# A change to a kernel

A Trainium2 kernel in Tile for eight cores. Each change is traced through the code before it is run; then its result is given, and at the end why.

## The inputs

From the reference program:

~~~python
kernel_name = 'mk_seq_postln_d1_jaxref_r8_5f2724'
_drawn_inputs = setup_float32
def setup_float32(seed: int=0):
    np.random.seed(seed)
    _w = jnp.asarray
    def _L0_attn_setup():
        import jax, jax.numpy as jnp
        import numpy as np
        D_MODEL = 128
        N_HEADS = 16
        HEAD_DIM = D_MODEL // N_HEADS
        key = jax.random.key(0)
        ks = jax.random.split(key, 5)
        x = jax.random.normal(ks[0], (2, 256, D_MODEL), dtype=jnp.float32)
        s_in = 1.0 / np.sqrt(D_MODEL)
        qkv_w = jax.random.uniform(ks[1], (3 * D_MODEL, D_MODEL), jnp.float32, -s_in, s_in)
        qkv_b = jax.random.uniform(ks[2], (3 * D_MODEL,), jnp.float32, -s_in, s_in)
        out_w = jax.random.uniform(ks[3], (D_MODEL, D_MODEL), jnp.float32, -s_in, s_in)
        out_b = jax.random.uniform(ks[4], (D_MODEL,), jnp.float32, -s_in, s_in)
        return {'x': x, 'qkv_w': qkv_w, 'qkv_b': qkv_b, 'out_w': out_w, 'out_b': out_b}
    _L0_attn_in = _L0_attn_setup()
    def _L0_ffn_setup():
        import jax, jax.numpy as jnp
        import numpy as np
        E = 8
        TOPK = 2
        def _moe_forward(x, Wg, W1, W2, W3):
            B, S, D = x.shape
            xt = x.reshape(-1, D)
            T = xt.shape[0]
            logits = xt @ Wg.T
            scores = jax.nn.softmax(logits, axis=-1)
            w, idx = jax.lax.top_k(scores, TOPK)
            w = w / (w.sum(axis=-1, keepdims=True) + 1e-20)
            cw = jnp.zeros((T, E), xt.dtype).at[jnp.arange(T)[:, None], idx].add(w)
            h = jax.nn.silu(jnp.einsum('td,ehd->teh', xt, W1)) * jnp.einsum('td,ehd->teh', xt, W3)
            out = jnp.einsum('teh,edh->ted', h, W2)
            y = jnp.einsum('te,ted->td', cw, out)
            return y.reshape(B, S, D)
        key = jax.random.key(0)
        k0, k1, k2, k3, k4 = jax.random.split(key, 5)
        B, S, D, H = (1, 256, 128, 352)
        scale = 0.02
        x = jax.random.normal(k0, (B, S, D), jnp.float32)
        Wg = jax.random.normal(k1, (E, D), jnp.float32) * scale
        W1 = jax.random.normal(k2, (E, H, D), jnp.float32) * scale
        W2 = jax.random.normal(k3, (E, D, H), jnp.float32) * scale
        W3 = jax.random.normal(k4, (E, H, D), jnp.float32) * scale
        return {'x': x, 'Wg': Wg, 'W1': W1, 'W2': W2, 'W3': W3}
    _L0_ffn_in = _L0_ffn_setup()
    _d = {'L0_attn_x': _L0_attn_in['x'], 'L0_attn_qkv_w': _L0_attn_in['qkv_w'], 'L0_attn_qkv_b': _L0_attn_in['qkv_b'], 'L0_attn_out_w': _L0_attn_in['out_w'], 'L0_attn_out_b': _L0_attn_in['out_b'], 'L0_ffn_Wg': _L0_ffn_in['Wg'], 'L0_ffn_W1': _L0_ffn_in['W1'], 'L0_ffn_W2': _L0_ffn_in['W2'], 'L0_ffn_W3': _L0_ffn_in['W3']}
    _x0 = _d['L0_attn_x']
    _d['L0_attn_x'] = jax.random.normal(jax.random.fold_in(jax.random.key(0), 1), (32, 256, 128), dtype=_x0.dtype)
    del _x0
    return _d
def setup_float32(seed=0):
    import zlib
    import numpy as np
    out = dict(_drawn_inputs(seed))
    spreads = {}
    factors = {'L0_ffn_Wg': 8.0, 'L0_ffn_W1': 8.0, 'L0_ffn_W2': 8.0, 'L0_ffn_W3': 8.0}
    for name, (base, spread) in spreads.items():
        noise = np.random.default_rng([zlib.crc32(name.encode()), seed]).standard_normal(out[name].shape)
        drawn = base * np.exp(spread * noise) if base else spread * noise
        out[name] = jnp.asarray(drawn.astype(out[name].dtype))
    for name, factor in factors.items():
        out[name] = (out[name] * factor).astype(out[name].dtype)
    return out
def setup_inputs():
    return {k: jnp.asarray(v).astype(jnp.bfloat16) for k, v in setup_float32(0).items()}
~~~

## The kernel

This version passes the check below. Lines that stand in the diff are not repeated here, as marked.

~~~python
import numpy as np
import ml_dtypes
import concourse.bass as bass
from concourse import mybir
from contextlib import ExitStack
F32 = mybir.dt.float32
BF = mybir.dt.bfloat16
I32 = mybir.dt.int32
U32 = mybir.dt.uint32
ACT = mybir.ActivationFunctionType
ALU = mybir.AluOpType
AX = mybir.AxisListType
ET = mybir.EngineType
NB = 4
S = 256
T = NB * S
D = 128
H = 16
E = 8
HID = 352
NF = E * HID // 128
SCALE = 1.0 / float(np.sqrt(8.0))
SAFE = 60.0
EPS = 1e-5
def input_shard_spec():
    return {"L0_attn_x": (("core_a", "core_b", "hbm"), None, None)}
def _consts():
    p = np.arange(128)
    cf = np.zeros((128, 48), np.float32)
    for j in range(4):
        cf[:, j] = (p % 32) // 8 == j
        cf[:, 4 + j] = ((p % 32) // 8 == (j + 1) % 4) & (p % 8 == 0)
    cf[:, 8] = EPS
# ... lines 34 to 39 stand in the diff
    neg = np.where(p[None, :] > p[:, None], np.float32(-3e38), np.float32(0)).astype(np.float32)
    return cf, cb.astype(ml_dtypes.bfloat16), neg
def kernel(tc, ins, outs):
    nc = tc.nc
    with ExitStack() as es:
        _body(tc, nc, es, ins, outs[0])
def _body(tc, nc, es, ins, out):
    x = ins["L0_attn_x"][:, :, :].flatten_outer_dims()
    cf_np, cb_np, neg_np = _consts()
    cf_d = nc.inline_tensor(cf_np, name="cf_d")
    cb_d = nc.inline_tensor(cb_np, name="cb_d")
# ... lines 51 to 206 stand in the diff
        ix = wk.tile([128, 2, 8], U32, name="ix")
        for t in range(2):
# ... lines 209 to 225 stand in the diff
        nc.vector.tensor_tensor(out=ex[:], in0=ex[:], in1=mk[:], op=ALU.mult)
        nc.vector.tensor_tensor(out=ex[:], in0=ex[:], in1=sm[:].to_broadcast([128, 2, 8]), op=ALU.mult)
        s2 = wk.tile([128, 2, 1], F32, name="s2")
# ... lines 229 to 289 stand in the diff
        return [(0, 128)]
    if cut == 32:
        return [(0, 32), (32, 32), (64, 64)]
    if cut == 64:
        return [(0, 64), (64, 64)]
    return [(0, 64), (64, 32), (96, 32)]
def _true_max(tc, nc, big, misc, Qp, Kp, neg, ident):
    with tc.tile_pool(name="tm", bufs=2) as tm:
        for b in range(NB):
            for t in range(2):
                q0 = b * S + t * 128
                n = 128 * (t + 1)
                mp = tm.tile([128, 4, 128], BF, name="mp")
                nc.vector.memset(mp[:], 0.0)
                for j in range(4):
                    for gg in range(2):
                        Sp = big()
                        for i in range(2):
                            rg = slice(32 * (gg * 2 + i), 32 * (gg * 2 + i) + 32)
# ... lines 309 to 316 stand in the diff
                            r = 32 * (gg * 2 + i) + 8 * ((j + 1) % 4)
                            nc.vector.tensor_scalar(out=mp[:, j, r:r + 1], in0=mx[:, i, :], scalar1=-1.0, scalar2=None, op0=ALU.mult)
                for j in range(4):
                    pm = misc([128, 128])
                    nc.tensor.matmul(pm[:], lhsT=mp[:, j, :], rhs=ident, start=True, stop=True)
                    nc.vector.tensor_tensor(out=Qp[:, j, q0:q0 + 128], in0=pm[:], in1=Qp[:, j, q0:q0 + 128], op=ALU.add)
~~~

## The check

Each version is built for the chip and then run in the instruction-level simulator with its race detector on. The run must end, and the outputs must be finite and agree with the reference within bounds. A version can fail by a data race, a semaphore race, a deadlock, NaN or inf, wrong values, a read of memory that it has not written, or a refusal by the build. The simulator fills memory that was never written with NaN and refuses most reads of bytes that still belong to an earlier tile. Tile gives a tile its slot at its first write; tiles of one tag take their slots in the order in which the code first writes them, while other ready work may be reordered; a deadlock over slots is found when the kernel is built. The race detector takes semaphore waits and drains, with what follows from them, as order. Queue order serves between TensorE's matmuls and transposes, except in the row-tile case below; on another engine it does not order a compute instruction's write after an earlier compute instruction's read, whatever the distance. It also counts as data races, when nothing orders them, two engines on one PSUM bank and 32-partition quadrant, reads included; two matmuls from different row tiles of one tiling mode into one bank and quadrant; and two Pool instructions in which different Q7 cores both read or both write the same 16 partitions, the cores being counted from each operand's start partition. A wait on an engine's compute instruction covers its earlier compute instructions. Most reads of SBUF or PSUM bytes last written under another tensor's name are refused, padding included.

## Change 1, to the kernel above

~~~diff
--- before.py
+++ after.py
@@ -34,6 +34,8 @@
     cf[:, 16:32] = (p[:, None] // 8 == np.arange(16)[None, :])
     cf[:, 32:40] = np.arange(8)[None, :]
     cf[:, 40:48] = np.arange(8)[None, :]
+    cf[:, 9] = -0.5
+    cf[:, 10] = -0.5
     cb = np.zeros((128, 256), np.float32)
     cb[:, :128] = np.eye(128)
     cb[:, 128:] = np.eye(128) - 1.0 / 128
@@ -51,156 +53,227 @@
     neg_d = nc.inline_tensor(neg_np, name="neg_d")
     sb = es.enter_context(tc.tile_pool(name="sb", bufs=1))
     wk = es.enter_context(tc.tile_pool(name="wk", bufs=2))
-    ps = es.enter_context(tc.tile_pool(name="ps", bufs=3, space=bass.MemoryType.PSUM))
+    mp_ = es.enter_context(tc.tile_pool(name="psm", bufs=2, space=bass.MemoryType.PSUM))
+    bigA = tc.tile_pool(name="psa", bufs=2, space=bass.MemoryType.PSUM)
+    pa = bigA.__enter__()
     def big():
-        return ps.tile([128, 2, 512], F32, name="big", tag="big", bufs=3)
+        return pa.tile([128, 3, 512], F32, name="big", tag="big", bufs=2)
     def misc(shape, dt=F32):
-        return ps.tile(shape, dt, name="misc", tag="misc", bufs=2)
+        return mp_.tile(shape, dt, name="misc", tag="misc", bufs=2)
     xT = sb.tile([128, T], BF, name="xT")
     nc.sync.dma_start_transpose(xT[:, None, :], x)
-    qkvT = sb.tile([128, 3 * D], BF, name="qkvT")
-    nc.sync.dma_start_transpose(qkvT[:, None, :], ins["L0_attn_qkv_w"][:, :])
-    cf = sb.tile([128, 48], F32, name="cf")
-    nc.scalar.dma_start(out=cf[:], in_=cf_d[:, :])
-    bqkv = sb.tile([128, 3], BF, name="bqkv")
-    nc.scalar.dma_start(out=bqkv[:], in_=ins["L0_attn_qkv_b"][:].rearrange("(c p) -> p c", p=128))
     cb = sb.tile([128, 256], BF, name="cb")
     nc.scalar.dma_start(out=cb[:], in_=cb_d[:, :])
+    qkvn = sb.tile([128, 3, 128], BF, name="qkvn")
+    nc.scalar.dma_start(out=qkvn[:], in_=ins["L0_attn_qkv_w"][:, :].rearrange("(c p) d -> p c d", p=128))
+    cf = sb.tile([128, 48], F32, name="cf")
+    nc.gpsimd.dma_start(out=cf[:], in_=cf_d[:, :])
+    bqkv = sb.tile([128, 3], BF, name="bqkv")
+    nc.gpsimd.dma_start(out=bqkv[:], in_=ins["L0_attn_qkv_b"][:].rearrange("(c p) -> p c", p=128))
     wo = sb.tile([128, 128], BF, name="wo")
-    nc.scalar.dma_start(out=wo[:], in_=ins["L0_attn_out_w"][:, :])
+    nc.gpsimd.dma_start(out=wo[:], in_=ins["L0_attn_out_w"][:, :])
     wg = sb.tile([8, 128], BF, name="wg")
-    nc.scalar.dma_start(out=wg[:], in_=ins["L0_ffn_Wg"][:, :])
+    nc.gpsimd.dma_start(out=wg[:], in_=ins["L0_ffn_Wg"][:, :])
     bo = sb.tile([128, 1], BF, name="bo")
-    nc.scalar.dma_start(out=bo[:], in_=ins["L0_attn_out_b"][:].rearrange("(p c) -> p c", c=1))
+    nc.gpsimd.dma_start(out=bo[:], in_=ins["L0_attn_out_b"][:].rearrange("(p c) -> p c", c=1))
     w1t = sb.tile([128, E * HID], BF, name="w1t")
     nc.sync.dma_start_transpose(w1t[:, None, :], ins["L0_ffn_W1"][:, :, :].flatten_outer_dims())
     w3t = sb.tile([128, E * HID], BF, name="w3t")
     nc.sync.dma_start_transpose(w3t[:, None, :], ins["L0_ffn_W3"][:, :, :].flatten_outer_dims())
     w2n = sb.tile([128, E, HID], BF, name="w2n")
-    nc.scalar.dma_start(out=w2n[:], in_=ins["L0_ffn_W2"][:, :, :].rearrange("e d h -> d e h"))
+    nc.sync.dma_start(out=w2n[:], in_=ins["L0_ffn_W2"][:, :, :].rearrange("e d h -> d e h"))
     w2t = sb.tile([128, NF, 128], BF, name="w2t")
     nc.sync.dma_start_transpose(w2t[:], w2n[:].rearrange("d e h -> d (e h)"))
     neg = sb.tile([128, 128], F32, name="neg")
-    nc.scalar.dma_start(out=neg[:], in_=neg_d[:, :])
+    nc.sync.dma_start(out=neg[:], in_=neg_d[:, :])
     ident = cb[:, 0:128]
-    Vaug = sb.tile([128, 2 * NB, H, 9], BF, name="Vaug")
-    nc.gpsimd.memset(Vaug[:], 1.0)
+    warm = sb.tile([1, 8], F32, name="warm")
+    nc.vector.memset(warm[:], 0.0)
+    nc.scalar.activation(warm[:], warm[:], ACT.Exp)
     ones1 = sb.tile([1, 128], BF, name="ones1")
-    nc.gpsimd.memset(ones1[:], 1.0)
-    QT = sb.tile([128, T], BF, name="QT")
-    KT = sb.tile([128, T], BF, name="KT")
+    nc.vector.memset(ones1[:], 1.0)
+    VV = sb.tile([128, 4 * NB, 8, 18], BF, name="VV")
+    nc.gpsimd.memset(VV[:], 0.0)
+    nc.gpsimd.memset(VV[0:64, :, :, 8:9], 1.0)
+    nc.gpsimd.memset(VV[64:128, :, :, 17:18], 1.0)
+    mask = sb.tile([128, 64], BF, name="mask")
+    nc.gpsimd.memset(mask[:], 3e38)
+    nc.gpsimd.affine_select(out=mask[0:64, :], in_=mask[0:64, :], pattern=[[1, 64]], base=0, channel_multiplier=-1, compare_op=ALU.is_ge, fill=0.0)
+    nc.gpsimd.affine_select(out=mask[64:128, :], in_=mask[64:128, :], pattern=[[1, 64]], base=0, channel_multiplier=-1, compare_op=ALU.is_ge, fill=0.0)
+    hsum = sb.tile([128, 32], BF, name="hsum")
+    nc.gpsimd.memset(hsum[:], 0.0)
+    nc.gpsimd.tensor_copy(out=hsum[:, 0:16], in_=cf[:, 16:32])
+    identf = sb.tile([128, 128], F32, name="identf")
+    nc.gpsimd.tensor_copy(out=identf[:], in_=ident)
+    QK = sb.tile([128, NB, 2, S], BF, name="QK")
     Qp = sb.tile([128, 4, T], BF, name="Qp")
     Kp = sb.tile([128, 4, T], BF, name="Kp")
-    for c in range(2):
-        cs = slice(c * 512, c * 512 + 512)
-        pq = big()
-        nc.tensor.matmul(pq[:, 0, :], lhsT=qkvT[:, 0:128], rhs=xT[:, cs], start=True, stop=True)
-        nc.tensor.matmul(pq[:, 1, :], lhsT=qkvT[:, 128:256], rhs=xT[:, cs], start=True, stop=True)
-        nc.vector.tensor_scalar(out=QT[:, cs], in0=pq[:, 0, :], scalar1=bqkv[:, 0:1], scalar2=None, op0=ALU.add)
-        nc.scalar.activation(KT[:, cs], pq[:, 1, :], ACT.Identity, bias=bqkv[:, 1:2])
-        for j in range(4):
-            nc.vector.tensor_scalar(out=Qp[:, j, cs], in0=QT[:, cs], scalar1=cf[:, j:j + 1], scalar2=None, op0=ALU.mult)
-            nc.vector.tensor_scalar(out=Kp[:, j, cs], in0=KT[:, cs], scalar1=cf[:, j:j + 1], scalar2=cf[:, 4 + j:5 + j], op0=ALU.mult, op1=ALU.add)
-    for c in range(2):
-        pv = misc([128, 4, 128])
-        for t in range(4):
-            k = c * 4 + t
-            nc.tensor.matmul(pv[:, t, :], lhsT=xT[:, k * 128:k * 128 + 128], rhs=qkvT[:, 256:384], start=True, stop=True)
-        nc.vector.tensor_copy(out=Vaug[:, c * 4:c * 4 + 4, :, 0:8], in_=pv[:].rearrange("p t (h d) -> p t h d", d=8))
+    SQ = sb.tile([128, NB, 2, S], BF, name="SQ")
     CG = sb.tile([128, 144], BF, name="CG")
     WO2 = sb.tile([128, 144], BF, name="WO2")
-    nc.vector.tensor_copy(out=CG[:, 0:128], in_=cb[:, 128:256])
-    pw = misc([128, 8], BF)
-    nc.tensor.transpose(pw[:], wg[:], cb[0:8, 0:8])
-    wgT = sb.tile([128, 8], BF, name="wgT")
-    nc.vector.tensor_copy(out=wgT[:], in_=pw[:])
-    pg = misc([128, 8])
-    nc.tensor.matmul(pg[:], lhsT=cb[:, 128:256], rhs=wgT[:], start=True, stop=True)
-    nc.vector.tensor_copy(out=CG[:, 128:136], in_=pg[:])
-    nc.vector.tensor_tensor(out=CG[:, 136:144], in0=pg[:], in1=CG[:, 128:136], op=ALU.subtract)
-    pwo = misc([128, 144])
-    nc.tensor.matmul(pwo[:], lhsT=wo[:], rhs=CG[:], start=True, stop=True)
-    g2 = sb.tile([128, 144], F32, name="g2")
-    nc.vector.tensor_copy(out=g2[:], in_=pwo[:])
-    nc.vector.tensor_copy(out=WO2[:, 0:128], in_=g2[:, 0:128])
-    nc.vector.tensor_tensor(out=g2[:, 128:136], in0=g2[:, 128:136], in1=g2[:, 136:144], op=ALU.add)
-    nc.vector.tensor_copy(out=WO2[:, 128:136], in_=g2[:, 128:136])
-    nc.vector.tensor_tensor(out=WO2[:, 136:144], in0=g2[:, 128:136], in1=WO2[:, 128:136], op=ALU.subtract)
-    pb = misc([1, 144])
-    nc.tensor.matmul(pb[:], lhsT=bo[:], rhs=CG[:], start=True, stop=False)
-    nc.tensor.matmul(pb[:], lhsT=bqkv[:, 2:3], rhs=WO2[:], start=False, stop=True)
     brow = sb.tile([1, 144], BF, name="brow")
-    nc.vector.tensor_copy(out=brow[:], in_=pb[:])
-    qk = sb.tile([128, 2], F32, name="qk")
-    nc.vector.tensor_reduce(out=qk[:, 0:1], in_=QT[:], axis=AX.X, op=ALU.max, apply_absolute_value=True)
-    nc.vector.tensor_reduce(out=qk[:, 1:2], in_=KT[:], axis=AX.X, op=ALU.max, apply_absolute_value=True)
-    qkp = sb.tile([128, 1], F32, name="qkp")
-    nc.vector.tensor_tensor(out=qkp[:], in0=qk[:, 0:1], in1=qk[:, 1:2], op=ALU.mult)
-    pbd = misc([1, 16])
-    nc.tensor.matmul(pbd[:], lhsT=qkp[:], rhs=cf[:, 16:32], start=True, stop=True)
-    bmax = sb.tile([1, 2], F32, name="bmax")
-    nc.vector.tensor_reduce(out=bmax[:, 0:1], in_=pbd[:], axis=AX.X, op=ALU.max)
     flag = sb.tile([1, 1], I32, name="flag")
-    nc.vector.tensor_scalar(out=flag[:], in0=bmax[:, 0:1], scalar1=SAFE / SCALE, scalar2=None, op0=ALU.is_le)
-    rv = nc.values_load(flag[:], engines=[ET.PE, ET.DVE, ET.Pool], min_val=0, max_val=1,
-                        skip_runtime_bounds_check_because="the flag is the result of a comparison, 0 or 1")
-    with tc.If(rv < 1):
-        _true_max(tc, nc, big, misc, Qp, Kp, neg, ident)
-    x1Ts, xes = [], []
-    for b in range(NB):
-        O = misc([128, 2, H, 16])
-        for j in range(4):
-            for gg in range(2):
-                Sp = big()
-                for i in range(2):
-                    g = gg * 2 + i
-                    rg = slice(32 * g, 32 * g + 32)
-                    k0 = b * S
-                    nc.tensor.matmul(Sp[:, i, 0:256], lhsT=Kp[rg, j, k0:k0 + 128], rhs=Qp[rg, j, k0:k0 + 256], start=True, stop=True)
-                    nc.tensor.matmul(Sp[:, i, 256:384], lhsT=Kp[rg, j, k0 + 128:k0 + 256], rhs=Qp[rg, j, k0 + 128:k0 + 256], start=True, stop=True)
-                P = wk.tile([128, 2, 3, 128], BF, name="P", tag="P", bufs=4)
-                nc.scalar.activation(P[:].rearrange("p i c q -> p i (c q)"), Sp[:, :, 0:384], ACT.Exp, scale=SCALE)
-                nc.gpsimd.affine_select(out=P[:, :, 0::2, :], in_=P[:, :, 0::2, :], pattern=[[0, 2], [0, 2], [1, 128]], base=0,
-                                        channel_multiplier=-1, compare_op=ALU.is_ge, fill=0.0)
-                for i in range(2):
-                    h = 4 * (gg * 2 + i) + j
-                    nc.tensor.matmul(O[:, 0, h, 0:9], lhsT=P[:, i, 0, :], rhs=Vaug[:, 2 * b, h, :], start=True, stop=True)
-                    nc.tensor.matmul(O[:, 1, h, 0:9], lhsT=P[:, i, 1, :], rhs=Vaug[:, 2 * b, h, :], start=True, stop=False)
-                    nc.tensor.matmul(O[:, 1, h, 0:9], lhsT=P[:, i, 2, :], rhs=Vaug[:, 2 * b + 1, h, :], start=False, stop=True)
+    qkvT = sb.tile([128, 3, 128], BF, name="qkvT")
+    def prep_w():
+        pw = misc([128, 3, 128], BF)
+        for c in range(3):
+            nc.tensor.transpose(pw[:, c, :], qkvn[:, c, :], ident)
+        nc.vector.tensor_copy(out=qkvT[:], in_=pw[:])
+    def prep_qk(b, js):
+        cs = slice(b * S, b * S + S)
+        pq = misc([128, 2, S])
+        nc.tensor.matmul(pq[:, 0, :], lhsT=qkvT[:, 0, :], rhs=xT[:, cs], start=True, stop=True)
+        nc.tensor.matmul(pq[:, 1, :], lhsT=qkvT[:, 1, :], rhs=xT[:, cs], start=True, stop=True)
+        nc.vector.tensor_scalar(out=QK[:, b, 0, :], in0=pq[:, 0, :], scalar1=bqkv[:, 0:1], scalar2=None, op0=ALU.add)
+        nc.scalar.activation(QK[:, b, 1, :], pq[:, 1, :], ACT.Identity, bias=bqkv[:, 1:2])
+        for j in js:
+            pad_qk(b, j)
+    def pad_qk(b, j):
+        cs = slice(b * S, b * S + S)
+        nc.vector.tensor_scalar(out=Qp[:, j, cs], in0=QK[:, b, 0, :], scalar1=cf[:, j:j + 1], scalar2=None, op0=ALU.mult)
+        nc.vector.tensor_scalar(out=Kp[:, j, cs], in0=QK[:, b, 1, :], scalar1=cf[:, j:j + 1], scalar2=cf[:, 4 + j:5 + j], op0=ALU.mult, op1=ALU.add)
+    def prep_v(b):
+        pv = misc([128, 4, 64])
+        wv = qkvT[:, 2, :].rearrange("c (p a d) -> c p a d", a=2, d=8)
+        for k in range(4):
+            c0 = b * S + 64 * k
+            for a in range(2):
+                nc.tensor.matmul(pv[64 * a:64 * a + 64, k, :], lhsT=xT[:, c0:c0 + 64], rhs=wv[:, :, a, :], start=True, stop=True)
+        for a in range(2):
+            nc.vector.tensor_copy(out=VV[64 * a:64 * a + 64, 4 * b:4 * b + 4, :, 9 * a:9 * a + 8],
+                                  in_=pv[64 * a:64 * a + 64, :, :].rearrange("p k (h d) -> p k h d", d=8))
+    def small_w():
+        nc.vector.tensor_copy(out=CG[:, 0:128], in_=cb[:, 128:256])
+        pw = misc([128, 8], BF)
+        nc.tensor.transpose(pw[:], wg[:], cb[0:8, 0:8])
+        wgT = sb.tile([128, 8], BF, name="wgT")
+        nc.vector.tensor_copy(out=wgT[:], in_=pw[:])
+        pg = misc([128, 8])
+        nc.tensor.matmul(pg[:], lhsT=cb[:, 128:256], rhs=wgT[:], start=True, stop=True)
+        nc.vector.tensor_copy(out=CG[:, 128:136], in_=pg[:])
+        nc.vector.tensor_tensor(out=CG[:, 136:144], in0=pg[:], in1=CG[:, 128:136], op=ALU.subtract)
+    def small_w2():
+        pwo = misc([128, 144])
+        nc.tensor.matmul(pwo[:], lhsT=wo[:], rhs=CG[:], start=True, stop=True)
+        g2 = sb.tile([128, 144], F32, name="g2")
+        nc.vector.tensor_copy(out=g2[:], in_=pwo[:])
+        nc.gpsimd.tensor_copy(out=WO2[:, 0:128], in_=g2[:, 0:128])
+        nc.gpsimd.tensor_tensor(out=g2[:, 128:136], in0=g2[:, 128:136], in1=g2[:, 136:144], op=ALU.add)
+        nc.gpsimd.tensor_copy(out=WO2[:, 128:136], in_=g2[:, 128:136])
+        nc.gpsimd.tensor_tensor(out=WO2[:, 136:144], in0=g2[:, 128:136], in1=WO2[:, 128:136], op=ALU.subtract)
+    def small_w3():
+        pb = misc([1, 144])
+        nc.tensor.matmul(pb[:], lhsT=bo[:], rhs=CG[:], start=True, stop=False)
+        nc.tensor.matmul(pb[:], lhsT=bqkv[:, 2:3], rhs=WO2[:], start=False, stop=True)
+        nc.vector.tensor_copy(out=brow[:], in_=pb[:])
+    def bound1():
+        for b in range(NB):
+            nc.gpsimd.tensor_tensor(out=SQ[:, b], in0=QK[:, b], in1=QK[:, b], op=ALU.mult)
+    nmax = sb.tile([128, 1], F32, name="nmax")
+    bmax = sb.tile([1, 1], F32, name="bmax")
+    def bound2():
+        pn = misc([128, 512])
+        for b in range(NB):
+            nc.tensor.matmul(pn[32 * b:32 * b + 32, :], lhsT=hsum[:], rhs=SQ[:, b].rearrange("p w q -> p (w q)"), start=True, stop=True)
+        nc.vector.tensor_reduce(out=nmax[:], in_=pn[:], axis=AX.X, op=ALU.max)
+    def bound3():
+        pbd = misc([1, 128])
+        nc.tensor.matmul(pbd[:], lhsT=nmax[:], rhs=identf[:], start=True, stop=True)
+        nc.vector.tensor_reduce(out=bmax[:], in_=pbd[:], axis=AX.X, op=ALU.max)
+        nc.vector.tensor_scalar(out=flag[:], in0=bmax[:], scalar1=SAFE / SCALE, scalar2=None, op0=ALU.is_le)
+    Ps, Os = {}, {}
+    def grp(k):
+        return k // 4, (k % 4) // 2, (k % 4) % 2
+    def g_s(k):
+        b, jj, gg = grp(k)
+        Sp = big()
+        for pi in range(2):
+            rg = slice(32 * (2 * gg + pi), 32 * (2 * gg + pi) + 32)
+            for kt, (bank, c0) in enumerate([(pi, 0), (pi, 256), (2, 128 * pi), (pi, 448)]):
+                k0 = b * S + 64 * kt
+                n = S - 64 * kt
+                for a in range(2):
+                    j = 2 * jj + a
+                    nc.tensor.matmul(Sp[64 * a:64 * a + 64, bank, c0:c0 + n], lhsT=Kp[rg, j, k0:k0 + 64], rhs=Qp[rg, j, k0:k0 + n], start=True, stop=True)
+        return Sp
+    def g_exp(k, Sp):
+        if k not in Ps:
+            Ps[k] = wk.tile([128, 1280], BF, name="P", tag="P", bufs=6)
+        P = Ps[k]
+        nc.scalar.activation(P[:], Sp[:].rearrange("p i q -> p (i q)")[:, 0:1280], ACT.Exp, scale=SCALE)
+        for hf in (slice(0, 64), slice(64, 128)):
+            v = P[hf, 0:1024].rearrange("p (i q) -> p i q", i=2)
+            nc.gpsimd.affine_select(out=v[:, :, 0:64], in_=v[:, :, 0:64], pattern=[[0, 2], [1, 64]], base=0, channel_multiplier=-1, compare_op=ALU.is_ge, fill=0.0)
+            nc.gpsimd.affine_select(out=v[:, :, 448:512], in_=v[:, :, 448:512], pattern=[[0, 2], [1, 64]], base=0, channel_multiplier=-1, compare_op=ALU.is_ge, fill=0.0)
+        v = P[:, 0:1024].rearrange("p (i q) -> p i q", i=2)[:, :, 256:320]
+        nc.vector.tensor_tensor(out=v, in0=v, in1=mask[:, None, :].to_broadcast([128, 2, 64]), op=ALU.min)
+        v = P[:, 1024:1280].rearrange("p (i q) -> p i q", i=2)[:, :, 0:64]
+        nc.vector.tensor_tensor(out=v, in0=v, in1=mask[:, None, :].to_broadcast([128, 2, 64]), op=ALU.min)
+    def g_av(k):
+        b, jj, gg = grp(k)
+        if k % 4 == 0 and b not in Os:
+            Os[b] = misc([128, 2, 8, 18])
+        O, P = Os[b], Ps[k]
+        for pi in range(2):
+            p = 2 * (2 * gg + pi) + jj
+            c = 512 * pi
+            c2 = 1024 + 128 * pi
+            v = [VV[:, 4 * b + kt, p, :] for kt in range(4)]
+            nc.tensor.matmul(O[:, 0, p, :], lhsT=P[:, c:c + 128], rhs=v[0], start=True, stop=False)
+            nc.tensor.matmul(O[64:128, 0, p, :], lhsT=P[:, c + 256:c + 320], rhs=v[1], start=False, stop=True)
+            nc.tensor.matmul(O[:, 1, p, :], lhsT=P[:, c + 128:c + 256], rhs=v[0], start=True, stop=False)
+            nc.tensor.matmul(O[:, 1, p, :], lhsT=P[:, c + 320:c + 448], rhs=v[1], start=False, stop=False)
+            nc.tensor.matmul(O[:, 1, p, :], lhsT=P[:, c2:c2 + 128], rhs=v[2], start=False, stop=False)
+            nc.tensor.matmul(O[64:128, 1, p, :], lhsT=P[:, c + 448:c + 512], rhs=v[3], start=False, stop=True)
+    Ons, RSs, mvs, rstds, x1s, cws, x1Ts, xes = {}, {}, {}, {}, {}, {}, {}, {}
+    def f_norm(b):
+        Ov = Os[b][:].rearrange("p t h (a v) -> p t (h a) v", a=2)
         rec = wk.tile([128, 2, H, 1], F32, name="rec")
-        nc.vector.reciprocal(out=rec[:], in_=O[:, :, :, 8:9])
-        On = wk.tile([128, 2, 128], BF, name="On")
-        nc.vector.tensor_tensor(out=On[:].rearrange("p t (h d) -> p t h d", d=8), in0=O[:, :, :, 0:8],
+        nc.vector.reciprocal(out=rec[:], in_=Ov[:, :, :, 8:9])
+        On = Ons[b] = wk.tile([128, 2, 128], BF, name="On")
+        nc.vector.tensor_tensor(out=On[:].rearrange("p t (h d) -> p t h d", d=8), in0=Ov[:, :, :, 0:8],
                                 in1=rec[:].to_broadcast([128, 2, H, 8]), op=ALU.mult)
+    OTs = {}
+    def f_ot(b):
         pt = misc([128, 2, 128], BF)
         for t in range(2):
-            nc.tensor.transpose(pt[:, t, :], On[:, t, :], ident)
-        OT = wk.tile([128, 2, 128], BF, name="OT")
+            nc.tensor.transpose(pt[:, t, :], Ons[b][:, t, :], ident)
+        OT = OTs[b] = wk.tile([128, 2, 128], BF, name="OT")
         nc.vector.tensor_copy(out=OT[:], in_=pt[:])
+    def f_r(b):
+        OT = OTs[b]
         R = misc([128, 2, 144])
         for t in range(2):
             q0 = b * S + t * 128
             nc.tensor.matmul(R[:, t, :], lhsT=OT[:, t, :], rhs=WO2[:], start=True, stop=False)
             nc.tensor.matmul(R[:, t, :], lhsT=xT[:, q0:q0 + 128], rhs=CG[:], start=False, stop=False)
             nc.tensor.matmul(R[:, t, :], lhsT=ones1[:], rhs=brow[:], start=False, stop=True)
-        RS = wk.tile([128, 2, 144], F32, name="RS")
+        RS = RSs[b] = wk.tile([128, 2, 144], F32, name="RS")
         nc.vector.tensor_copy(out=RS[:], in_=R[:])
+        rstd, mv = ln_stats([RS[:, t, 0:128] for t in range(2)])
+        x1 = x1s[b] = wk.tile([128, 2, 128], BF, name="x1")
+        for t in range(2):
+            nc.vector.tensor_scalar(out=x1[:, t, :], in0=RS[:, t, 0:128], scalar1=mv[:, t, 0:1], scalar2=rstd[:, t, :], op0=ALU.subtract, op1=ALU.mult)
+        rstds[b] = rstd
+    def ln_stats(srcs):
         st = wk.tile([128, 2, 6], F32, name="st")
         mv = wk.tile([128, 2, 2], F32, name="mv")
         for t in range(2):
-            nc.vector.bn_stats(out=st[:, t, :], in_=RS[:, t, 0:128])
+            nc.vector.bn_stats(out=st[:, t, :], in_=srcs[t])
             nc.vector.bn_aggr(out=mv[:, t, :], in_=st[:, t, :])
+        ve = wk.tile([128, 2, 1], F32, name="ve")
+        nc.gpsimd.tensor_scalar(out=ve[:], in0=mv[:, :, 1:2], scalar1=EPS, scalar2=None, op0=ALU.add)
         rstd = wk.tile([128, 2, 1], F32, name="rstd")
-        nc.scalar.activation(rstd[:], mv[:, :, 1:2], ACT.Ln, bias=cf[:, 8:9])
-        nc.scalar.activation(rstd[:], rstd[:], ACT.Exp, scale=-0.5)
-        x1 = wk.tile([128, 2, 128], BF, name="x1")
-        for t in range(2):
-            nc.vector.tensor_scalar(out=x1[:, t, :], in0=RS[:, t, 0:128], scalar1=mv[:, t, 0:1], scalar2=rstd[:, t, :], op0=ALU.subtract, op1=ALU.mult)
+        nc.gpsimd.tensor_tensor(out=rstd[:], in0=ve[:], in1=cf[:, 9:11].rearrange("p (t o) -> p t o", o=1), op=ALU.pow)
+        return rstd, mv
+    def f_x1t(b):
         px = misc([128, 2, 128], BF)
         for t in range(2):
-            nc.tensor.transpose(px[:, t, :], x1[:, t, :], ident)
-        x1T = sb.tile([128, 256], BF, name="x1T%d" % b)
+            nc.tensor.transpose(px[:, t, :], x1s[b][:, t, :], ident)
+        x1T = x1Ts[b] = sb.tile([128, 256], BF, name="x1T%d" % b)
         nc.vector.tensor_copy(out=x1T[:], in_=px[:].rearrange("p t q -> p (t q)"))
+    def f_gate(b):
+        RS, rstd = RSs[b], rstds[b]
         L = wk.tile([128, 2, 8], F32, name="L")
         nc.vector.tensor_tensor(out=L[:], in0=RS[:, :, 128:136], in1=RS[:, :, 136:144], op=ALU.add)
         m8 = wk.tile([128, 2, 8], F32, name="m8")
@@ -209,17 +282,25 @@
             nc.vector.max(out=m8[:, t, :], in_=L[:, t, :])
             nc.vector.max_index(out=ix[:, t, :], in_max=m8[:, t, :], in_values=L[:, t, :])
         ixf = wk.tile([128, 2, 2], F32, name="ixf")
-        nc.vector.tensor_copy(out=ixf[:], in_=ix[:, :, 0:2])
+        nc.gpsimd.tensor_copy(out=ixf[:], in_=ix[:, :, 0:2])
         io = cf[:, 32:48].rearrange("p (t e) -> p t e", e=8)
         mk = wk.tile([128, 2, 8], F32, name="mk")
         mk2 = wk.tile([128, 2, 8], F32, name="mk2")
         nc.vector.tensor_tensor(out=mk[:], in0=io, in1=ixf[:, :, 0:1].to_broadcast([128, 2, 8]), op=ALU.is_equal)
         nc.vector.tensor_tensor(out=mk2[:], in0=io, in1=ixf[:, :, 1:2].to_broadcast([128, 2, 8]), op=ALU.is_equal)
-        nc.vector.tensor_tensor(out=mk[:], in0=mk[:], in1=mk2[:], op=ALU.add)
+        nc.gpsimd.tensor_tensor(out=mk[:], in0=mk[:], in1=mk2[:], op=ALU.add)
         nc.vector.tensor_tensor(out=L[:], in0=L[:], in1=m8[:, :, 0:1].to_broadcast([128, 2, 8]), op=ALU.subtract)
         nc.vector.tensor_tensor(out=L[:], in0=L[:], in1=rstd[:].to_broadcast([128, 2, 8]), op=ALU.mult)
+        Ls[b] = L
+        mks[b] = mk
+    Ls, mks = {}, {}
+    def f_cw(b):
+        L, mk = Ls[b], mks[b]
         ex = wk.tile([128, 2, 8], F32, name="ex")
-        nc.scalar.activation(ex[:], L[:], ACT.Exp)
+        if b < NB - 1:
+            nc.scalar.activation(ex[:], L[:], ACT.Exp)
+        else:
+            nc.gpsimd.tensor_tensor(out=ex[:], in0=ebase[:], in1=L[:], op=ALU.pow)
         sm = wk.tile([128, 2, 1], F32, name="sm")
         nc.vector.tensor_reduce(out=sm[:], in_=ex[:], axis=AX.X, op=ALU.add)
         nc.vector.reciprocal(out=sm[:], in_=sm[:])
@@ -229,61 +310,130 @@
         nc.vector.tensor_reduce(out=s2[:], in_=ex[:], axis=AX.X, op=ALU.add)
         nc.vector.tensor_scalar(out=s2[:], in0=s2[:], scalar1=1e-20, scalar2=None, op0=ALU.add)
         nc.vector.reciprocal(out=s2[:], in_=s2[:])
-        cw = wk.tile([128, 2, 8], BF, name="cw")
+        cw = cws[b] = wk.tile([128, 2, 8], BF, name="cw")
         nc.vector.tensor_tensor(out=cw[:], in0=ex[:], in1=s2[:].to_broadcast([128, 2, 8]), op=ALU.mult)
+    ebase = sb.tile([128, 2, 8], F32, name="ebase")
+    nc.gpsimd.memset(ebase[:], float(np.e))
+    def f_cwt(b):
         pc = misc([16, 128], BF)
-        nc.tensor.transpose(pc[:], cw[:].rearrange("p t e -> p (t e)"), ident)
+        nc.tensor.transpose(pc[:], cws[b][:].rearrange("p t e -> p (t e)"), ident)
         cwT = wk.tile([16, 128], BF, name="cwT")
         nc.vector.tensor_copy(out=cwT[:], in_=pc[:])
         cwd = nc.dram_tensor("cwd%d" % b, [16, 128], BF)
         nc.sync.dma_start(out=cwd[:, :], in_=cwT[:])
         CW = wk.tile([128, 2, 8, 128], BF, name="CW")
         nc.sync.dma_start(out=CW[:], in_=cwd[:, :].rearrange("(o t e) q -> o t e q", o=1, t=2).to_broadcast([128, 2, 8, 128]))
-        xe = sb.tile([128, 8, 256], BF, name="xe%d" % b)
-        for e in range(E):
-            nc.vector.tensor_tensor(out=xe[:, e, :].rearrange("p (t q) -> p t q", q=128), in0=CW[:, :, e, :], in1=x1T[:].rearrange("p (t q) -> p t q", q=128), op=ALU.mult)
-        x1Ts.append(x1T)
-        xes.append(xe)
-    for b in range(NB):
-        x1T, xe = x1Ts[b], xes[b]
-        Y = [misc([128, 128]), misc([128, 128])]
-        for t in range(2):
-            nc.tensor.matmul(Y[t][:], lhsT=x1T[:, t::2], rhs=ident, start=True, stop=False)
-        for u in range(NF // 2):
-            HH = big()
-            for s in range(2):
-                f0 = (2 * u + s) * 128
-                nc.tensor.matmul(HH[:, 0, s * 256:s * 256 + 256], lhsT=w1t[:, f0:f0 + 128], rhs=x1T[:], start=True, stop=True)
-            for s in range(2):
-                f0 = (2 * u + s) * 128
-                for lo, w in _pieces(f0):
-                    e = (f0 + lo) // HID
-                    nc.tensor.matmul(HH[lo:lo + w, 1, s * 256:s * 256 + 256], lhsT=w3t[:, f0 + lo:f0 + lo + w], rhs=xe[:, e, :], start=True, stop=True)
-            sl = wk.tile([128, 512], BF, name="sl", tag="sl", bufs=3)
-            nc.scalar.activation(sl[:], HH[:, 0, :], ACT.Silu)
-            hT = wk.tile([128, 2, 256], BF, name="hT", tag="hT", bufs=4)
-            nc.vector.tensor_tensor(out=hT[:].rearrange("p s q -> p (s q)"), in0=HH[:, 1, :], in1=sl[:], op=ALU.mult)
-            for s in range(2):
-                k = 2 * u + s
-                for t in range(2):
-                    nc.tensor.matmul(Y[t][:], lhsT=hT[:, s, t::2], rhs=w2t[:, k, :], start=False, stop=(k == NF - 1))
-        st = wk.tile([128, 2, 6], F32, name="st")
-        mv = wk.tile([128, 2, 2], F32, name="mv")
-        for t in range(2):
-            nc.vector.bn_stats(out=st[:, t, :], in_=Y[t][:])
-            nc.vector.bn_aggr(out=mv[:, t, :], in_=st[:, t, :])
-        rstd = wk.tile([128, 2, 1], F32, name="rstd")
-        nc.scalar.activation(rstd[:], mv[:, :, 1:2], ACT.Ln, bias=cf[:, 8:9])
-        nc.scalar.activation(rstd[:], rstd[:], ACT.Exp, scale=-0.5)
+        xe = xes[b] = sb.tile([128, 2, 8, 128], BF, name="xe%d" % b)
+        for t in range(2):
+            nc.vector.tensor_tensor(out=xe[:, t], in0=CW[:, t], in1=x1Ts[b][:, None, 128 * t:128 * t + 128].to_broadcast([128, 8, 128]), op=ALU.mult)
+    hTs, Ys = {}, {}
+    def m_h(n, hh):
+        b, u = n // 11, n % 11
+        HH = hh.tile([128, 2, 512], F32, name="HH", tag="HH", bufs=3)
+        for s in range(2):
+            f0 = (2 * u + s) * 128
+            nc.tensor.matmul(HH[:, 0, s * 256:s * 256 + 256], lhsT=w1t[:, f0:f0 + 128], rhs=x1Ts[b][:], start=True, stop=True)
+        for s in range(2):
+            f0 = (2 * u + s) * 128
+            for lo, w in _pieces(f0):
+                e = (f0 + lo) // HID
+                nc.tensor.matmul(HH[lo:lo + w, 1, s * 256:s * 256 + 256], lhsT=w3t[:, f0 + lo:f0 + lo + w], rhs=xes[b][:, :, e, :], start=True, stop=True)
+        sl = wk.tile([128, 512], BF, name="sl", tag="sl", bufs=3)
+        nc.scalar.activation(sl[:], HH[:, 0, :], ACT.Silu)
+        hT = hTs[n] = wk.tile([128, 2, 256], BF, name="hT", tag="hT", bufs=24)
+        nc.vector.tensor_tensor(out=hT[:].rearrange("p s q -> p (s q)"), in0=HH[:, 1, :], in1=sl[:], op=ALU.mult)
+    def m_y(n):
+        b, u = n // 11, n % 11
+        if u == 0:
+            Ys[b] = misc([128, 2, 128])
+            for t in range(2):
+                nc.tensor.matmul(Ys[b][:, t, :], lhsT=x1Ts[b][:, t::2], rhs=ident, start=True, stop=False, skip_group_check=True)
+        for s in range(2):
+            k = 2 * u + s
+            for t in range(2):
+                nc.tensor.matmul(Ys[b][:, t, :], lhsT=hTs[n][:, s, t::2], rhs=w2t[:, k, :], start=False, stop=(k == NF - 1), skip_group_check=True)
+        if u == 10:
+            fin(b)
+    def fin(b):
+        Y = Ys[b]
+        rstd, mv = ln_stats([Y[:, t, :] for t in range(2)])
         y = wk.tile([128, 2, 128], BF, name="y", tag="y", bufs=4)
         for t in range(2):
-            nc.vector.tensor_scalar(out=y[:, t, :], in0=Y[t][:], scalar1=mv[:, t, 0:1], scalar2=rstd[:, t, :], op0=ALU.subtract, op1=ALU.mult)
+            nc.vector.tensor_scalar(out=y[:, t, :], in0=Y[:, t, :], scalar1=mv[:, t, 0:1], scalar2=rstd[:, t, :], op0=ALU.subtract, op1=ALU.mult)
         every = sb.tile([128, 8, 256], BF, name="every%d" % b)
         with tc.collective(replica_groups=[list(range(8))], shared_outs=[every[:]], sems=1) as cc:
             (recv,) = cc.sems
             cc.remote_dma_broadcast_einops(every[:], y[:].rearrange("p t d -> p (t d)"), remote_sem=recv, repeat="R p f -> S p R f")
             cc.wait_inc(recv, 16, acquire=[every[:]])
         nc.sync.dma_start(out=out[:, :, :].rearrange("(r b) (p t) d -> b p r (t d)", b=NB, t=2)[b], in_=every[:])
+    tasks = {}
+    def due(step, f, *a):
+        tasks.setdefault(step, []).append((f, a))
+    NG = 4 * NB
+    due(0, prep_qk, 1, range(4))
+    due(0, prep_v, 0)
+    due(1, prep_qk, 2, range(4))
+    due(1, prep_v, 1)
+    due(2, prep_qk, 3, range(4))
+    due(2, bound1)
+    due(2, small_w)
+    due(3, bound2)
+    due(3, small_w2)
+    due(4, bound3)
+    due(4, small_w3)
+    due(4, prep_v, 2)
+    due(6, prep_v, 3)
+    for b in range(NB):
+        s0 = 4 * b + 5
+        due(s0, f_norm, b)
+        due(s0 + 1, f_ot, b)
+        due(s0 + 2, f_r, b)
+        due(s0 + 4, f_x1t, b)
+        due(s0 + 4, f_gate, b)
+        due(s0 + 5, f_cw, b)
+        due(s0 + 7, f_cwt, b)
+    IF_STEP = 5
+    with tc.manual_schedule(engines={ET.PE, ET.Activation}):
+        prep_w()
+        prep_qk(0, range(4))
+        sps = {}
+        for k in range(NG):
+            sps[k] = g_s(k)
+            g_exp(k, sps[k])
+            if k >= 2:
+                g_av(k - 2)
+            if k == IF_STEP:
+                rv = nc.values_load(flag[:], engines=[ET.PE, ET.DVE, ET.Pool, ET.Activation], min_val=0, max_val=1,
+                                    skip_runtime_bounds_check_because="the flag is the result of a comparison, 0 or 1")
+                with tc.If(rv < 1):
+                    _true_max(tc, nc, big, misc, Qp, Kp, neg, ident)
+                    for r in range(IF_STEP + 1):
+                        if r < 4:
+                            del Ps[r]
+                        g_exp(r, g_s(r))
+                        if r < 4:
+                            g_av(r)
+            for f, a in tasks.pop(k, []):
+                f(*a)
+        bigA.__exit__(None, None, None)
+        hh = es.enter_context(tc.tile_pool(name="psh", bufs=3, space=bass.MemoryType.PSUM, reuse_waits="tile"))
+        ydone = 0
+        nsteps = 11 * NB
+        for n in range(nsteps):
+            m_h(n, hh)
+            if n < 2:
+                g_av(NG - 2 + n)
+            for f, a in tasks.pop(NG + n, []):
+                f(*a)
+            if n >= 13:
+                for _ in range(2):
+                    if ydone < n - 1:
+                        m_y(ydone)
+                        ydone += 1
+        while ydone < nsteps:
+            m_y(ydone)
+            ydone += 1
+    assert not tasks
 def _pieces(f0):
     cut = -f0 % HID
     if cut == 0 or cut >= 128:
@@ -309,8 +459,8 @@
                             nc.tensor.matmul(Sp[:, i, 0:n], lhsT=Qp[rg, j, q0:q0 + 128], rhs=Kp[rg, j, b * S:b * S + n], start=True, stop=True)
                         ms = tm.tile([128, 2, 256], F32, name="ms")
                         if t:
-                            nc.vector.tensor_copy(out=ms[:, :, 0:128], in_=Sp[:, :, 0:128])
-                        nc.vector.tensor_tensor(out=ms[:, :, n - 128:n], in0=Sp[:, :, n - 128:n], in1=neg[:, None, :].to_broadcast([128, 2, 128]), op=ALU.add)
+                            nc.vector.tensor_copy(out=ms[:, :, 0:128], in_=Sp[:, 0:2, 0:128])
+                        nc.vector.tensor_tensor(out=ms[:, :, n - 128:n], in0=Sp[:, 0:2, n - 128:n], in1=neg[:, None, :].to_broadcast([128, 2, 128]), op=ALU.add)
                         mx = tm.tile([128, 2, 1], F32, name="mx")
                         nc.vector.tensor_reduce(out=mx[:], in_=ms[:, :, 0:n], axis=AX.X, op=ALU.max)
                         for i in range(2):
~~~

### Trace

1. The diff, hunk by hunk.
   - `_consts`: columns 9 and 10 of `cf` become -0.5.
   - Setup: the PSUM pools become `psm` (`misc`, 2 slots of one bank) and `psa` (`big`, `[128, 3, 512]`, 2 slots of three banks). Loads move between queues. New tiles: `qkvn`, `VV`, `mask`, `hsum`, `identf`, `QK`, `SQ`, `warm`.
   - Attention: `g_s`, `g_exp`, `g_av` use 64-key blocks and head pairs, with `P` in 6 slots.
   - Bound: `bound1` to `bound3` write `SQ`, `nmax`, `bmax`, `flag`.
   - Gate: Pool takes small operations and `pow`; the last batch uses `ebase`.
   - MoE: pool `psh`, `HH` 3 slots of two banks, `hT` 24 slots, and `Y` becomes one tile `misc([128, 2, 128])`.
   - Schedule: `due` steps, with `manual_schedule` for PE and Activation.
   - `_true_max`: the reads become `Sp[:, 0:2, ...]`.

2. PSUM count. `misc` takes 2 banks and `big` 2 x 3 = 6, which makes 8. After `bigA.__exit__`, `HH` takes 3 x 2 = 6, again 8. It closes.

3. SBUF. The large `sb` tiles, in bytes per partition, include four weight tiles of 5632, `xe` 4 x 4096, `every` 4 x 4096, `Qp` and `Kp` 8192 each, and `VV` 4608. In `wk`, `hT` takes 24 x 1024, `P` 6 x 2560 and `CW` 2 x 4096. The whole is near 150 KiB against about 208, so there is room.

4. `P` layout, by hand. For `pi=0`: `kt=0` gives columns 0-255 of bank 0, `kt=1` (n=192) gives 256-447, `kt=3` (n=64) gives 448-511, and `kt=2` (n=128) gives 0-127 of bank 2. For `pi=1` the same ranges fall in bank 1, and `kt=2` gives 128-255 of bank 2. The exponential reads 0:1280, which is banks 0 and 1 and the first 256 columns of bank 2. Every column is written on both halves `64 * a`, so no unwritten byte is read.

5. Who shares bank 2, and from which rows of the array? The operands are `lhsT=Kp[rg, j, k0:k0 + 64]` with `rg = slice(32 * (2 * gg + pi), ...)`. For k=0, `pi=0` reads partitions 0-31 and `pi=1` reads 32-63. Each matmul is K=32, M=64, so these are row tiles 0 and 32 of one tiling mode. The output is `Sp[64 * a:64 * a + 64, bank, ...]`.
   - `pi=0`, `kt=2`, `a=0`: row tile 0, bank 2, partitions 0-63, columns 0-127.
   - `pi=1`, `kt=2`, `a=0`: row tile 32, bank 2, partitions 0-63, columns 128-255.
   Disjoint columns do not help. The Trainium skill's PSUM page states that TensorE writes from different row tiles of one tiling mode into one bank and quadrant collide, and that software must synchronise them.

6. Is anything placed between the two that orders them? Six matmuls lie between: `pi=0` `kt=2` `a=1`, `kt=3` twice, and `pi=1` `kt=0` and `kt=1` partly counted as four more, which makes seven. All are K=32 matmuls of the same form. Corrected count: 1 + 2 + 2 + 2 = 7. None is a full-array matmul, and none waits for something that follows the `pi=0` write. The operands `Kp` and `Qp` come from VectorE writes in `prep_qk`, which precede `g_s(0)`, and the reader `g_exp` starts after both. Tile gives two TensorE instructions queue order only, and the check says that queue order does not serve across row tiles. The old code had `Sp[:, i, ...]`, one bank per row group, so the sharing is new. It recurs in every `g_s(k)`, k=0 to 15. This is a data race on every run.

7. `g_av`: each lhsT is K=128, a single row span. `O[:, 0, p, :]` starts, then `O[64:128, 0, p, :]` adds; then `O[:, 1, p, :]` starts and is completed. The groups follow one another, so a start clears only the bits of groups already finished. The block P columns `c + 256:c + 320` are queries 64-127 and land on rows 64-127. `VV` holds zeros outside its own head's half, so the pair sum separates. It closes.

8. `misc` slots: `Os[0]` is held from k=2 to `f_norm(0)` at k=5, while the other slot turns over. `Os[1]` is first written at k=6. The last `f_cwt` falls at step 24, which is n=8, and `Ys[0]` is first written at n=13. At most two are live. `P` holds six slots at k=5, and `g_av(3)` has run by then, so the rewritten tiles in the `If` find slots freed. `hT` never runs more than about 14 ahead of `m_y`. No cycle is seen.

9. Flag: `bound3` at step 4 writes `flag`, and `values_load` stands in step 5. `SQ` is written in `bound1` at step 2, after `prep_qk(3)`. The writers precede.

10. `Y` in one bank. For `u == 0` the loop issues `matmul(Ys[b][:, 0, :], ..., start=True)` and then `matmul(Ys[b][:, 1, :], ..., start=True)`. Both fall in one 2 KiB bank and all four quadrants. Taking `start=True` as the group's first-matmul flag, the second clears the written bits of columns 0-127, as the Trainium skill's PSUM page describes for two open groups. The next `start=False` into `Ys[b][:, 0, :]` finds the bits clear and overwrites. The residual `x1` of even tokens is lost, and layer norm then gives finite but wrong rows. `skip_group_check=True` does not change the bits. The old code held `Y` as two tiles in two banks. This is a second fault, much later in the run.

11. Pool: the halves `VV[64:128]` follow `VV[:]` with overlapping bytes, a dependency that Tile tracks. The two halves of `P` in `affine_select` are disjoint. `pow` operands are in SBUF. The Trainium skill does not say whether Pool's `tensor_tensor` takes `pow`, so that stays a small build risk.

12. Ranking. The bank-2 collision of row tiles stands in the first `g_s(0)`, needs no particular data and is ordered by nothing. The lost residual in `Y` appears only in the final values. The forecast is a data race at `Sp[64 * a:64 * a + 64, 2, ...]` between `pi=0` and `pi=1`, with wrong values behind it should the race go unreported.

Verdict before the run: it fails with a data race (chance of passing: 4 in 100).

### Result

The version failed with a data race.

~~~text
concourse.bass_interp.WorkerRaceCondition: Worker process crashed during simulation: 1 (exit code 1), 2 (exit code 1), 3 (exit code 1), 4 (exit code 1), 5 (exit code 1), 6 (exit code 1), 7 (exit code 1), 8 (exit code 1)
Worker 1 raised bass_rust.PsumBankConflict: PSUM bank conflict (core 0): PE WRITE(big_183) and the earlier PE WRITE(big_183) both use PSUM bank 4, partitions 0-31, and nothing orders them: the earlier instruction is PE instruction #20 and engine PE is only synchronized with PE instructions through #10. PSUM collision: two Tensor Engine matmuls from different row tiles (stationary operands at SBUF partitions 0 and 32, tiling mode 32x64) write the same PSUM bank quadrant (partitions 0-63 and 0-63) without ordering. The PE array runs different row tiles of one tiling mode concurrently; on trn2 th [cut]
Prior Instruction I-188 :  PE Matmult out=[dt.float32@big_183_set+1024:[[1536, 64], [1, 128]]] in=[dt.bfloat16@Qp_151_set+128:[[4096, 32], [1, 128]], dt.bfloat16@Kp_152_set+128:[[4096, 32], [1, 64]]] start_tensor_calc=True stop_tensor_calc=True tile_size=(32, 64) tile_position=(0, 0) ldweights=False  layer=timed_kernel
Current Instruction I-196 :  PE Matmult out=[dt.float32@big_183_set+1152:[[1536, 64], [1, 128]]] in=[dt.bfloat16@Qp_151_set+131200:[[4096, 32], [1, 128]], dt.bfloat16@Kp_152_set+131200:[[4096, 32], [1, 64]]] start_tensor_calc=True stop_tensor_calc=True tile_size=(32, 64) tile_position=(32, 0) ldweights=False  layer=timed_kernel
Prior Instruction Traceback:
File "kernel.py", line 47, in kernel
_body(tc, nc, es, ins, outs[0])
File "kernel.py", line 401, in _body
sps[k] = g_s(k)
File "kernel.py", line 197, in g_s
nc.tensor.matmul(Sp[64 * a:64 * a + 64, bank, c0:c0 + n], lhsT=Kp[rg, j, k0:k0 + 64], rhs=Qp[rg, j, k0:k0 + n], start=True, stop=True
~~~

## Trying a fix

Steps 5 and 6: I-188 at `tile_position=(0, 0)` and I-196 at `(32, 0)` are the `kt=2`, `a=0` writes of `pi=0` and `pi=1` into PSUM bank 4. Each `big` tile needs a single row tile. The slip in step 10, two `start=True` in one bank, is mended too.

~~~diff
--- before.py
+++ after.py
@@ -189,10 +189,10 @@
         Sp = big()
         for pi in range(2):
-            rg = slice(32 * (2 * gg + pi), 32 * (2 * gg + pi) + 32)
+            rg = slice(32 * (2 * jj + gg), 32 * (2 * jj + gg) + 32)
             for kt, (bank, c0) in enumerate([(pi, 0), (pi, 256), (2, 128 * pi), (pi, 448)]):
                 k0 = b * S + 64 * kt
                 n = S - 64 * kt
                 for a in range(2):
-                    j = 2 * jj + a
+                    j = 2 * pi + a
                     nc.tensor.matmul(Sp[64 * a:64 * a + 64, bank, c0:c0 + n], lhsT=Kp[rg, j, k0:k0 + 64], rhs=Qp[rg, j, k0:k0 + n], start=True, stop=True)
         return Sp
@@ -216,5 +216,5 @@
         O, P = Os[b], Ps[k]
         for pi in range(2):
-            p = 2 * (2 * gg + pi) + jj
+            p = 2 * (2 * jj + gg) + pi
             c = 512 * pi
             c2 = 1024 + 128 * pi
@@ -348,5 +348,5 @@
             Ys[b] = misc([128, 2, 128])
             for t in range(2):
-                nc.tensor.matmul(Ys[b][:, t, :], lhsT=x1Ts[b][:, t::2], rhs=ident, start=True, stop=False, skip_group_check=True)
+                nc.tensor.matmul(Ys[b][:, t, :], lhsT=x1Ts[b][:, t::2], rhs=ident, start=(t == 0), stop=False, skip_group_check=True)
         for s in range(2):
             k = 2 * u + s
~~~

Row group `2 * jj + gg` is now fixed within each `g_s`, and `pi` picks the head pair. Pair `2 * (2 * jj + gg) + pi` still matches `VV`, and four groups cover all eight pairs. A reused `big` slot waits for its exponential. In `Y` the first start clears the bank, so the second half overwrites. Space is unchanged. Remaining risks are Pool `pow` and the `O` groups, whose last matmul covers only rows 64-127. Chance of passing: 58 in 100.

The patched version stopped with an error in the simulator.

~~~text
concourse.bass_interp.WorkerFailure: Worker process crashed during simulation: 1 (exit code 1), 2 (exit code 1), 3 (exit code 1), 4 (exit code 1), 5 (exit code 1), 6 (exit code 1), 7 (exit code 1), 8 (exit code 1)
Worker 1 raised RuntimeError: I-309: start=True matmul into misc_306 clears the has_written bits of its PSUM bank on partitions 0-127 while an accumulation group is still open there (no stop=True yet): that group's next start=False matmul would overwrite its partial sums instead of accumulating
(The other workers' errors are in this exception's `raised`, and on stderr.)
~~~

### A second try, on top of the first

The PE race no longer shows, and a second fault does. I-309 is a `start=True` write into `misc_306` on partitions 0-127 while a group is open there. The message quotes no code line, but the recount leaves `g_av`. There `O[:, 0, p, :]` opens 128 partitions with `stop=False`, and the only `stop=True` covers `O[64:128, 0, p, :]`. Partitions 0-63 stay open when `O[:, 1, p, :]` starts. Step 7 took that group as finished. The same slip ends the second group, whose `stop=True` also covers only 64-127. Here each group in `g_av` is to close all that it opened. In the first group the lower half has one term, so opening the halves apart closes each. In the second, the full-height `v[2]` matmul can come last.

~~~diff
--- before.py
+++ after.py
@@ -220,10 +220,11 @@
             c2 = 1024 + 128 * pi
             v = [VV[:, 4 * b + kt, p, :] for kt in range(4)]
-            nc.tensor.matmul(O[:, 0, p, :], lhsT=P[:, c:c + 128], rhs=v[0], start=True, stop=False)
+            nc.tensor.matmul(O[0:64, 0, p, :], lhsT=P[:, c:c + 64], rhs=v[0], start=True, stop=True)
+            nc.tensor.matmul(O[64:128, 0, p, :], lhsT=P[:, c + 64:c + 128], rhs=v[0], start=True, stop=False)
             nc.tensor.matmul(O[64:128, 0, p, :], lhsT=P[:, c + 256:c + 320], rhs=v[1], start=False, stop=True)
             nc.tensor.matmul(O[:, 1, p, :], lhsT=P[:, c + 128:c + 256], rhs=v[0], start=True, stop=False)
             nc.tensor.matmul(O[:, 1, p, :], lhsT=P[:, c + 320:c + 448], rhs=v[1], start=False, stop=False)
-            nc.tensor.matmul(O[:, 1, p, :], lhsT=P[:, c2:c2 + 128], rhs=v[2], start=False, stop=False)
-            nc.tensor.matmul(O[64:128, 1, p, :], lhsT=P[:, c + 448:c + 512], rhs=v[3], start=False, stop=True)
+            nc.tensor.matmul(O[64:128, 1, p, :], lhsT=P[:, c + 448:c + 512], rhs=v[3], start=False, stop=False)
+            nc.tensor.matmul(O[:, 1, p, :], lhsT=P[:, c2:c2 + 128], rhs=v[2], start=False, stop=True)
     Ons, RSs, mvs, rstds, x1s, cws, x1Ts, xes = {}, {}, {}, {}, {}, {}, {}, {}
     def f_norm(b):
~~~

Each group in `g_av` now ends with a matmul over every partition it opened, so no later start finds one open. The two halves lie in separate quadrants, and a start on one leaves the other's bits alone. The sums hold the same terms, with `v[3]` before `v[2]`. All operands span 128 rows, so no row tiles mix. Space is unchanged. Pool `pow`, the untaken `If` arm and the `Y` groups have not yet been reached. Chance of passing: 70 in 100.

The patched version passed the check.

The run confirms that the race is gone and that the build and simulator accept Pool's `pow`; no chip was run. Restricting one `g_s` to one row group cures the race, since bank 2 of a `big` tile is then written from one row tile only. "Each `big` tile needs a single row tile" is too strong: `_true_max` puts two into separate banks. The `O` edit mends group flags, with the same sums. No run tested the `Y` edit alone or shows that `If` arm "untaken".

## Why change 1 failed

The deciding rule, in the check, the message and the PSUM page alike, is that queue order does not serve across row tiles of one tiling mode in one bank and quadrant. The old kernel gave each row group its own bank through `Sp[:, i, ...]`.

The second fault rests on the simulator's rule for matmuls without `skip_group_check=True`, as those of `O` are: a `start=True` may not clear a bank and quadrant where a group has had no `stop=True`. The old groups in `O` opened and closed over all 128 partitions. On a chip the PSUM page gives `last_mm` no observable effect. Nothing was added later to the open rows of `O[:, 0, p, :]`, so that missing stop lost no sum there.

The PSUM page calls an overlap of the two row tiles a chip error. No run shows whether this pair overlaps on a chip: before the later write its own 32x64 tile streams 256 + 192 columns, against 128 for the earlier one, so harm is unclear.

The trace in hindsight. The forecast was right. Steps 5 and 6 decided it, and the corrected count of seven matmuls holds.

Step 7 is false in one point. It counts the groups of `O` as finished, but their last matmul has `stop=True` on rows 64-127 only; the second run refused that. The sums that it traced are right.

Step 10's second fault, two `start=True` matmuls in one bank of `Ys[b]`, follows from the PSUM page. The patched version does not have it, since it writes `start=(t == 0)`. The wrong values it would give in the failing version were not run.

Step 11 left open whether Pool's `tensor_tensor` takes `pow`. The patches do not touch those lines and the patched version passed, so the build and simulator accept them. A chip was not run.

To carry over. When scores of several row groups are packed into a shared PSUM bank, list for each matmul its row tile, tiling mode, bank and output quadrants. Two row tiles of one tiling mode with a common bank and quadrant need an order beyond the TensorE queue, even when their columns are disjoint. For each accumulation group, check also, for the simulator, that `stop=True` has covered every partition that its `start=True` opened before another `start=True` clears that bank and quadrant.
